# Unsplit fp32 products for three adjacency tiles per block in the first row of pass 1, with the x and u loads cut so that block 0 starts early

A Trainium2 kernel in raw Bass, reviewed for correctness before it was run.

## The reference

~~~python
import numpy as np
import jax
import jax.numpy as jnp
def _softmax(x, axis=-1):
    return jax.nn.softmax(x, axis=axis)
def _gelu(x):
    return jax.nn.gelu(x, approximate=True)
def _silu(x):
    return jax.nn.silu(x)
def _sigmoid(x):
    return jax.nn.sigmoid(x)
def _layernorm(x, axis=-1, eps=1e-05):
    m = jnp.mean(x, axis=axis, keepdims=True)
    v = jnp.var(x, axis=axis, keepdims=True)
    return (x - m) / jnp.sqrt(v + eps)
def _scatter_add(tgt, idx, src, axis=0):
    return tgt.at[idx].add(src)
def _segment_sum(src, seg, n):
    return jax.ops.segment_sum(src, seg, n)
kernel_name = 'mk_adj_preln_d4_adj_r2_d5c449'
def setup_inputs(seed: int=0):
    np.random.seed(seed)
    _w = jnp.asarray
    def _rec_inputs():
        import jax
        import jax.numpy as jnp
        _gk = jax.random.key(seed)
        x = -0.000929 + 1 * jax.random.normal(jax.random.fold_in(_gk, 1), (8192, 64), jnp.float32)
        _a = jax.random.bernoulli(jax.random.fold_in(_gk, 2), 0.000244141, (8192, 8192))
        _a = jnp.logical_or(_a, jnp.eye(8192, dtype=bool))
        _af = _a.astype(jnp.float32)
        _af = _af * jax.random.uniform(jax.random.fold_in(_gk, 3), (8192, 8192), jnp.float32, 0.05, 1)
        adj = _af
        return (x, adj)
    x, adj = _rec_inputs()
    def _L0_gnn_setup():
        import jax, jax.numpy as jnp
        import numpy as np
        P_DROP = 0.1
        key = jax.random.key(seed)
        k1, k2, k3 = jax.random.split(key, 3)
        N, D = (8192, 64)
        x = jax.random.normal(k1, (N, D), dtype=jnp.float32)
        adj = jax.random.uniform(k2, (N, N), dtype=jnp.float32)
        u = jax.random.uniform(k3, (N, D), dtype=jnp.float32)
        return {'x': x, 'adj': adj, 'u': u}
    _L0_gnn_all = _L0_gnn_setup()
    _L0_gnn_in = {k: v for k, v in _L0_gnn_all.items() if k in ('u',)}
    del _L0_gnn_all
    def _L1_gnn_setup():
        import jax, jax.numpy as jnp
        import numpy as np
        N = 8192
        D_IN = 64
        D_OUT = 64
        EDGE_P = 0.002
        key = jax.random.key(seed)
        kx, ka, kw = jax.random.split(key, 3)
        X = jax.random.normal(kx, (N, D_IN), dtype=jnp.float32)
        adj = (jax.random.uniform(ka, (N, N)) < EDGE_P).astype(jnp.float32)
        W = jax.random.normal(kw, (D_OUT, 2 * D_IN), dtype=jnp.float32) * (1.0 / np.sqrt(2 * D_IN))
        return {'X': X, 'adj': adj, 'W': W}
    _L1_gnn_all = _L1_gnn_setup()
    _L1_gnn_in = {k: v for k, v in _L1_gnn_all.items() if k in ('W',)}
    del _L1_gnn_all
    def _L2_gnn_setup():
        import jax, jax.numpy as jnp
        import numpy as np
        N = 5000
        DIM = 64
        F_CONST = 1.0
        B_CONST = 0.1
        R_CONST = 0.01
        key = jax.random.key(seed)
        k1, k2 = jax.random.split(key)
        t = jnp.zeros((1,), dtype=jnp.float32)
        x = jax.random.uniform(k1, (N, DIM), dtype=jnp.float32)
        A = jax.random.uniform(k2, (N, N), dtype=jnp.float32)
        return {'t': t, 'x': x, 'A': A}
    _L2_gnn_all = _L2_gnn_setup()
    _L2_gnn_in = {k: v for k, v in _L2_gnn_all.items() if k in ('t',)}
    del _L2_gnn_all
    def _L3_gnn_setup():
        import jax, jax.numpy as jnp
        import numpy as np
        N = 4096
        DIN = 64
        DH = 64
        DOUT = 64
        SPARSITY = 0.01
        key = jax.random.key(seed)
        ks = jax.random.split(key, 9)
        x = jax.random.normal(ks[0], (N, DIN), dtype=jnp.float32)
        A = (jax.random.uniform(ks[1], (N, N)) < SPARSITY).astype(jnp.float32)
        left_weights = jax.random.normal(ks[2], (N, N), dtype=jnp.float32)
        def lin(k, fan_in, fan_out):
            k1, k2 = jax.random.split(k)
            bound = 1.0 / np.sqrt(fan_in)
            W = jax.random.uniform(k1, (fan_out, fan_in), minval=-bound, maxval=bound, dtype=jnp.float32)
            b = jax.random.uniform(k2, (fan_out,), minval=-bound, maxval=bound, dtype=jnp.float32)
            return (W, b)
        W0, b0 = lin(ks[3], DIN, DH)
        W1, b1 = lin(ks[4], DH, DH)
        W2, b2 = lin(ks[5], DH, DOUT)
        return {'x': x, 'A': A, 'left_weights': left_weights, 'W0': W0, 'b0': b0, 'W1': W1, 'b1': b1, 'W2': W2, 'b2': b2}
    _L3_gnn_all = _L3_gnn_setup()
    _L3_gnn_in = {k: v for k, v in _L3_gnn_all.items() if k in ('W0', 'b0', 'W1', 'b1', 'W2', 'b2')}
    del _L3_gnn_all
    return {'x': x, 'adj': adj, 'L0_gnn_u': _L0_gnn_in['u'], 'L1_gnn_W': _L1_gnn_in['W'], 'L2_gnn_t': _L2_gnn_in['t'], 'L3_gnn_W0': _L3_gnn_in['W0'], 'L3_gnn_b0': _L3_gnn_in['b0'], 'L3_gnn_W1': _L3_gnn_in['W1'], 'L3_gnn_b1': _L3_gnn_in['b1'], 'L3_gnn_W2': _L3_gnn_in['W2'], 'L3_gnn_b2': _L3_gnn_in['b2']}
def reference(x, adj, L0_gnn_u, L1_gnn_W, L2_gnn_t, L3_gnn_W0, L3_gnn_b0, L3_gnn_W1, L3_gnn_b1, L3_gnn_W2, L3_gnn_b2):
    import jax
    import jax.numpy as jnp
    def _L0_gnn_ref(x, adj, u):
        import jax, jax.numpy as jnp
        import numpy as np
        P_DROP = 0.1
        keep = (u >= P_DROP).astype(x.dtype)
        x_drop = x * keep / (1.0 - P_DROP)
        return jnp.matmul(adj, x_drop)
    def _L1_gnn_ref(X, adj, W):
        import jax, jax.numpy as jnp
        import numpy as np
        N = 8192
        D_IN = 64
        D_OUT = 64
        EDGE_P = 0.002
        deg = jnp.sum(adj, axis=1, keepdims=True)
        nb_agg = adj @ X / jnp.maximum(deg, 1.0)
        X_cat = jnp.concatenate([X, nb_agg], axis=1)
        out = X_cat @ W.T
        return jax.nn.relu(out)
    def _L2_gnn_ref(t, x, A):
        import jax, jax.numpy as jnp
        import numpy as np
        N = 5000
        DIM = 64
        F_CONST = 1.0
        B_CONST = 0.1
        R_CONST = 0.01
        Ax = A @ x
        outer = R_CONST * jnp.sum(x * Ax, axis=1, keepdims=True)
        return F_CONST - B_CONST * x - outer
    def _L3_gnn_ref(x, A, left_weights, W0, b0, W1, b1, W2, b2):
        import jax, jax.numpy as jnp
        import numpy as np
        N = 4096
        DIN = 64
        DH = 64
        DOUT = 64
        SPARSITY = 0.01
        w = left_weights * A
        for W, b in ((W0, b0), (W1, b1), (W2, b2)):
            x = w @ x
            x = x @ W.T + b
        return x
    h = jnp.maximum(_layernorm(x, axis=-1), 0.0)
    x = x + _L0_gnn_ref(h, adj, L0_gnn_u)
    h = jnp.maximum(_layernorm(x, axis=-1), 0.0)
    x = x + _L1_gnn_ref(h, adj, L1_gnn_W)
    h = jnp.maximum(_layernorm(x, axis=-1), 0.0)
    x = x + _L2_gnn_ref(L2_gnn_t, h, adj)
    h = jnp.maximum(_layernorm(x, axis=-1), 0.0)
    x = x + _L3_gnn_ref(h, adj, adj, L3_gnn_W0, L3_gnn_b0, L3_gnn_W1, L3_gnn_b1, L3_gnn_W2, L3_gnn_b2)
    return x
_drawn_inputs = setup_inputs
def setup_inputs(seed=0):
    import zlib
    import numpy as np
    out = dict(_drawn_inputs(seed))
    spreads = {}
    factors = {}
    for name, (base, spread) in spreads.items():
        noise = np.random.default_rng([zlib.crc32(name.encode()), seed]).standard_normal(out[name].shape)
        drawn = base * np.exp(spread * noise) if base else spread * noise
        out[name] = jnp.asarray(drawn.astype(out[name].dtype))
    for name, factor in factors.items():
        out[name] = (out[name] * factor).astype(out[name].dtype)
    return out
~~~

## The kernel before

This version passed the check below.

~~~python
from contextlib import ExitStack
import concourse.bass as bass
from concourse import mybir
P = 128
N = 8192
D = 64
TILES = N // P
BT = 8
BLOCK = BT * P
BLOCKS = N // BLOCK
SUMS_POOL = (2, 6)
SUMS_DVE = (0, 3, 5)
ST = 4
CHUNK = 512
PASSES = 6
LINEAR = {2: 0, 4: 1, 5: 2, 6: 3}
NORM = {1: 0, 2: 1, 3: 2}
DIRECT = (3, 7)
SPLIT = [k for k in range(BT) if k not in DIRECT]
KEEP_FROM = 0.1
KEEP_SCALE = 1.0 / 0.9
EPS = 1e-5
TURN_H_AT, PE_AT = 0, 1
STEPS_AT = {1: (5, 6, 7), 2: (3, 4, 5), 3: (5, 6, 7), 4: (3, 4, 5), 5: (3, 4, 5), 6: (3, 4, 5)}
ALU = mybir.AluOpType
ACT = mybir.ActivationFunctionType
AX = mybir.AxisListType.X
F32 = mybir.dt.float32
F32R = mybir.dt.float32r
def bodies_before(s, r):
    if s == 1:
        return BLOCKS * r
    return BLOCKS * BLOCKS + (s - 2) * (BLOCKS * (BLOCKS + 1) // 2) + r * (r + 1) // 2
def squares_before(s, r):
    if s == 3:
        return r * (r - 1) // 2
    return BLOCKS * (BLOCKS - 1) // 2 + (s - 4) * (BLOCKS * (BLOCKS + 1) // 2) + r * (r + 1) // 2
def square_splits_before(s, r):
    return (s - 4) * (BLOCKS * (BLOCKS + 1) // 2) + r * (r + 1) // 2
def paired_before(r):
    return r * (r - 1) // 2
def static(r):
    return isinstance(r, int)
def in_register(eng, value, top=1 << 14):
    if static(value):
        return value
    return eng.snap(eng.to_reg(value), donate=True, min_val=0, max_val=top)
def place(eng, s, r):
    return r if s % 2 else in_register(eng, BLOCKS - 1 - r, BLOCKS - 1)
def row_blocks(eng, row):
    row(0, 0)
    with eng.Fori(0, BLOCKS // 2 - 1) as i:
        row(eng.snap(2 * i + 1), 1)
        row(eng.snap(2 * i + 2), 0)
    row(BLOCKS - 1, 1)
class Body:
    def __init__(self, s, g, b, c, q, rb, jb, j, paired, corner):
        self.s, self.rb, self.jb, self.j, self.paired, self.corner = s, rb, jb, j, paired, corner
        self.loaded = g
        self.squared = b
        self.split = c
        self.summed = q
def bodies(eng, s, r, run):
    g = bodies_before(s, r)
    b = squares_before(s, r) if s >= 3 else 0
    c = square_splits_before(s, r) if s >= 4 else 0
    q = paired_before(r) if s == 1 else 0
    g, b, c, q = [v if static(v) else eng.snap(v) for v in (g, b, c, q)]
    rb = place(eng, s, r)
    run(Body(s, g, b, c, q, rb, rb, r, False, True))
    if s == 1 and not (static(r) and r == BLOCKS - 1):
        with eng.Fori(r + 1, BLOCKS) as j:
            run(Body(s, (BLOCKS - 1) * r + j, 0, 0, q, rb, j, j, False, False))
    if not (static(r) and r == 0):
        with eng.Fori(0, r) as j:
            jb = place(eng, s, j)
            run(Body(s, (BLOCKS - 1) * r + BLOCKS + j if s == 1 else g + 1 + j,
                     b + j if s == 3 else b + 1 + j, c + 1 + j, q + j if s == 1 else 0, rb, jb, j, s < PASSES, False))
def half(s):
    return slice(0, D) if s % 2 else slice(D, 2 * D)
def build(nc, x_d, adj_d, u_d, w2_d, wl_d, eye_d, out_d):
    with ExitStack() as ctx:
        def sb(name, shape, dt=F32):
            return ctx.enter_context(nc.sbuf_tensor(name, shape, dt))
        def sem(name):
            return ctx.enter_context(nc.semaphore(name))
        adj = sb("adj", [P, BT, BLOCK])
        hi = sb("hi", [P, BT, BLOCK], F32R)
        lo = sb("lo", [P, BT, BLOCK], F32R)
        h = sb("h", [P, TILES, 2 * D])
        x = sb("x", [P, TILES, D])
        partial = sb("partial", [P, N])
        stat_two = sb("stat_two", [P, ST, 2, P], F32R)
        stat_one = sb("stat_one", [P, ST, 2, P], F32R)
        stat_raw = sb("stat_raw", [P, ST, P])
        tall = sb("tall", [P, BLOCK])
        lhs = sb("lhs", [P, BLOCK])
        w2 = sb("w2", [P, 2 * D])
        wl = sb("wl", [D + 1, 3, D])
        eye = sb("eye", [P, P])
        ones = sb("ones", [P, P], F32R)
        ones_raw = sb("ones_raw", [P, P])
        sum_pool = sb("sum_pool", [P, BLOCK])
        sum_dve = lhs
        zeros = sb("zeros", [P, P], F32R)
        xc = sb("xc", [P, BT, D])
        xsq = sb("xsq", [P, BT, D])
        degree_inv = sb("degree_inv", [P, TILES])
        rsum, mneg, vsum, var, std, r0, nt, rstd = [
            sb(name, [P, BT]) for name in ("rsum", "mneg", "vsum", "var", "std", "r0", "nt", "rstd")]
        ps = ctx.enter_context(nc.psum_tensor("ps", [P, 8 * CHUNK], F32))
        acc = [ps[:, 0:BLOCK], ps[:, BLOCK:2 * BLOCK]]
        one_acc, two_acc = acc
        degree = ps[:, 2 * BLOCK:3 * BLOCK]
        lin_two = ps[:, 2 * BLOCK:3 * BLOCK]
        lin = ps[:, 2 * BLOCK:2 * BLOCK + CHUNK]
        turned = ps[:, 3 * BLOCK:4 * BLOCK]
        adj_loaded = [sem(f"adj_loaded{k}") for k in range(BT)]
        x_loaded = sem("x_loaded")
        u_loaded = sem("u_loaded")
        weights_loaded = sem("weights_loaded")
        used = sem("used")
        copied = sem("copied")
        split = sem("split")
        squared = sem("squared")
        square_hi = sem("square_hi")
        square_split = sem("square_split")
        staged = sem("staged")
        stage_step = sem("stage_step")
        acc_taken_act = sem("acc_taken_act")
        acc_taken_dve = sem("acc_taken_dve")
        tall_half = sem("tall_half")
        h_copied = sem("h_copied")
        h_turned = sem("h_turned")
        tall_turned = sem("tall_turned")
        lhs_ready = sem("lhs_ready")
        lin_done = sem("lin_done")
        h_ready = sem("h_ready")
        added_pool = sem("added_pool")
        added_dve = sem("added_dve")
        degree_done = sem("degree_done")
        var_ready = sem("var_ready")
        std_ready = sem("std_ready")
        step = sem("step")
        out_ready = sem("out_ready")
        stored = sem("stored")
        def row_done(s, r):
            return BT * bodies_before(s, r + 1) + BT
        def cols(rb):
            return bass.ds(rb * BLOCK, BLOCK)
        def before(s, r):
            if static(r) and r == 0:
                return (s - 1, BLOCKS - 1, 1)
            return (s, r - 1, None)
        block = ctx.enter_context(nc.Block())
        @block.sync
        def _(sp):
            def load(o):
                for k in range(BT):
                    tile = in_register(sp, o.rb * TILES + o.jb * BT + k, BLOCKS * TILES - 1)
                    free = BT * o.loaded + k + 1
                    if o.s <= 2:
                        before = o.summed if o.s == 1 else paired_before(BLOCKS)
                        slots, added = (SUMS_POOL, added_pool) if k in SUMS_POOL else (SUMS_DVE, added_dve)
                        sums = in_register(sp, len(slots) * before + slots.index(k) + 1) if k in slots else None
                        sp.wait_ge(split, free)
                        if k in slots and (o.s == 1 or static(o.j) and o.j == 0 and o.corner):
                            sp.wait_ge(added, sums)
                    elif o.s == 3 or o.s == 4 and static(o.j) and o.j == 0 and o.corner or k in DIRECT:
                        sp.wait_ge(used, free)
                    else:
                        sp.wait_ge(square_split, len(SPLIT) * o.split + SPLIT.index(k) + 1)
                    sp.dma_start(adj[:, k, :], adj_d[tile]).then_inc(adj_loaded[k], 16)
            for s in range(1, PASSES + 1):
                row_blocks(sp, lambda r, parity, s=s: bodies(sp, s, r, load))
        @block.gpsimd
        def _(pool):
            def stage(o):
                s, own = o.s, half(o.s)
                pool.sem_clear(stage_step)
                if s == 1 and not o.paired:
                    if static(o.rb) and o.rb == 0:
                        pool.wait_ge(h_ready, o.j + 1)
                elif o.corner and static(o.j) and o.j == 0:
                    pool.wait_ge(h_ready, BLOCKS * s)
                elif o.paired:
                    pool.wait_ge(h_ready, BLOCKS * s + o.j + 1)
                steps = 0
                for k in range(BT):
                    pool.wait_ge(used, BT * o.loaded + BT - ST + k + 1)
                    tile = h[:, bass.ds(o.jb * BT + k, 1), :].rearrange("p a c -> p (a c)")
                    if s >= 4 and k in DIRECT:
                        nc.gpsimd.tensor_copy(stat_raw[:, k % ST, :] if o.paired else stat_raw[:, k % ST, own],
                                              tile if o.paired else tile[:, own]).then_inc(staged, 1)
                        continue
                    if s == 3:
                        src, a, b = tile[:, own], stat_two[:, k % ST, 0, 0:D], stat_two[:, k % ST, 0, D:2 * D]
                    elif o.paired:
                        src, a, b = tile, stat_two[:, k % ST, 0, :], stat_two[:, k % ST, 1, :]
                    else:
                        src, a, b = tile[:, own], stat_one[:, k % ST, 0, own], stat_one[:, k % ST, 1, own]
                    nc.gpsimd.tensor_copy(a, src).then_inc(stage_step, 1)
                    steps += 1
                    if s == 3 and o.paired:
                        nc.gpsimd.tensor_copy(stat_raw[:, k % ST, :], tile).then_inc(stage_step, 1)
                        steps += 1
                    pool.wait_ge(stage_step, steps)
                    nc.gpsimd.tensor_tensor(b, src, a.bitcast(F32), ALU.subtract).then_inc(staged, 1)
                    if s == 1 and o.paired and k in SUMS_POOL:
                        pool.wait_ge(adj_loaded[k], 16 * o.loaded + 16)
                        pool.wait_ge(acc_taken_dve, o.rb)
                        pool.wait_ge(added_pool, len(SUMS_POOL) * (o.summed + 1) + SUMS_POOL.index(k))
                        nc.gpsimd.tensor_tensor(sum_pool[:, :], sum_pool[:, :], adj[:, k, :],
                                                ALU.add).then_inc(added_pool, 1)
            def fill(half_tiles, value):
                nc.gpsimd.memset(half_tiles.bitcast(F32), value).then_inc(stage_step, 1)
            for s in range(1, PASSES + 1):
                if s in (1, 2, 5, 6):
                    pool.sem_clear(stage_step)
                    other = half(s + 1)
                    if s > 1:
                        pool.wait_ge(used, row_done(s - 1, BLOCKS - 1))
                    fill(stat_one[:, :, 0, other], 1.0 if s == 1 else 0.0)
                    fill(stat_one[:, :, 1, other], 0.0)
                    pool.wait_ge(stage_step, 2)
                row_blocks(pool, lambda r, parity, s=s: bodies(pool, s, r, stage))
            for r in range(BLOCKS):
                rb = place(pool, PASSES, r)
                pool.wait_ge(out_ready, r + 1)
                pool.dma_start(out_d[:, rb * BT:rb * BT + BT, :], x[:, rb * BT:rb * BT + BT, :]).then_inc(stored, 16)
            pool.wait_ge(stored, 16 * BLOCKS)
        @block.tensor
        def _(pe):
            def products(out, st, k, moving, start=False):
                for m in moving:
                    for c in range(0, BLOCK, CHUNK):
                        last = nc.tensor.matmul(out[:, c:c + CHUNK], st, m[:, k, c:c + CHUNK], start=start, stop=False,
                                                skip_group_check=True)
                    start = False
                return last
            def clear(out, whole):
                for c in range(0, BLOCK, P if whole else CHUNK):
                    nc.tensor.matmul(out[:, c:c + P], zeros[:, :], zeros[:, :], start=c % CHUNK == 0, stop=False,
                                     skip_group_check=True)
            def multiply(o, parity, steps):
                s, own = o.s, half(o.s)
                for k in range(BT):
                    pe.wait_ge(staged, BT * o.loaded + k + 1)
                    start = o.corner and k == 0
                    if s <= 3:
                        pe.wait_ge(split, BT * o.loaded + BT + k + 1)
                    elif k in DIRECT:
                        pe.wait_ge(squared, BT * o.squared + k + 1)
                    else:
                        pe.wait_ge(square_split, len(SPLIT) * o.split + len(SPLIT) + SPLIT.index(k) + 1)
                    if s == 3:
                        last = products(one_acc, stat_two[:, k % ST, 0, :], k, (hi, lo), start)
                        if o.paired:
                            pe.wait_ge(squared, BT * o.squared + k + 1)
                            last = products(two_acc, stat_raw[:, k % ST, :], k, (adj,))
                    elif s >= 4 and k in DIRECT:
                        if o.paired:
                            last = products(acc[parity], stat_raw[:, k % ST, :], k, (adj,))
                        else:
                            last = products(acc[parity][own, :], stat_raw[:, k % ST, own], k, (adj,))
                    else:
                        out = acc[parity] if s > 1 else two_acc if o.paired else one_acc
                        st = stat_two if o.paired else stat_one
                        products(out, st[:, k % ST, 0, :], k, (hi, lo), start)
                        last = products(out, st[:, k % ST, 1, :], k, (hi,))
                        if s == 1 and o.paired and k not in SUMS_POOL + SUMS_DVE:
                            last = products(degree, ones[:, :], k, (hi, lo))
                    last.then_inc(used, 1)
                    for do in steps.get(k, ()):
                        do()
            def turn_h(r):
                pe.wait_ge(h_copied, r + 1)
                pe.wait_ge(tall_half, BLOCKS + r)
                for t in range(BT):
                    last = nc.tensor.transpose(turned[:, t * P:(t + 1) * P], lhs[:, t * P:(t + 1) * P], eye[:, :])
                last.then_inc(h_turned, 1)
            def turn_sums(s, r):
                pe.wait_ge(acc_taken_dve, (s - 1) * BLOCKS + r + 1)
                pe.wait_ge(tall_half, (s - 1) * BLOCKS + r + 1)
                for t in range(BT):
                    last = nc.tensor.transpose(turned[:, t * P:(t + 1) * P], tall[:, t * P:(t + 1) * P], eye[:, :])
                last.then_inc(tall_turned, 1)
            def linear(s, r):
                w, to, n = (w2[:, :], lin_two, 2 * D) if s == 2 else (wl[:, LINEAR[s] - 1, :], lin, D)
                src = tall[:, :] if s == 2 else lhs[0:D + 1, :]
                if s > 2:
                    pe.wait_ge(acc_taken_dve, BLOCKS * (s - 1) + r + 1)
                else:
                    pe.wait_ge(lhs_ready, r + 1)
                    pe.wait_ge(tall_half, BLOCKS + r + 1)
                for t in range(BT):
                    last = nc.tensor.matmul(to[:, t * n:(t + 1) * n], src[:, t * P:(t + 1) * P], w, start=True, stop=True)
                last.then_inc(lin_done, 1)
            def steps_behind(s, r):
                if s in (1, 3):
                    return {PE_AT: [lambda: turn_sums(s, r)]}
                if s == 2:
                    return {TURN_H_AT: [lambda: turn_h(r)], PE_AT: [lambda: linear(s, r)]}
                return {PE_AT: [lambda: linear(s, r)]}
            pe.wait_ge(used, BT)
            pe.wait_ge(split, BT)
            pe.wait_ge(weights_loaded, 48)
            for s in range(1, PASSES + 1):
                def row(r, parity, s=s):
                    first = static(r) and r == 0
                    rows = BLOCKS * (s - 1) + r
                    if s > 1 or not first:
                        ago = 0 if s in (1, 3) or first else 1
                        pe.wait_ge(acc_taken_dve, rows - ago)
                        if s not in (2, 3, PASSES) or first and s != 3:
                            pe.wait_ge(acc_taken_act, rows - ago - (BLOCKS if s > 2 else 0))
                        elif s == 3 and not first:
                            pe.wait_ge(acc_taken_act, BLOCKS + r)
                    if s in (1, 3):
                        clear(two_acc, first)
                    if s == 1:
                        clear(degree, first)
                    behind = {} if first else steps_behind(*before(s, r)[:2])
                    bodies(pe, s, r, lambda o: multiply(o, parity, behind if o.corner else {}))
                    if s == 1 and not first:
                        pe.wait_ge(added_pool, len(SUMS_POOL) * (paired_before(r + 1) + 1))
                        pe.wait_ge(added_dve, len(SUMS_DVE) * (paired_before(r + 1) + 1))
                        products(degree, ones_raw[:, :], 0, (sum_pool[:, :].unsqueeze(1),
                                                             sum_dve[:, :].unsqueeze(1))).then_inc(degree_done, 1)
                row_blocks(pe, row)
                for do in [do for _, dos in sorted(steps_behind(s, BLOCKS - 1).items()) for do in dos]:
                    do()
        @block.scalar
        def _(act):
            act.dma_start(x[:, :, :], x_d).then_inc(x_loaded, 16)
            act.dma_start(partial[:, 0:TILES * D].rearrange("p (t d) -> p t d", d=D), u_d).then_inc(u_loaded, 16)
            act.dma_start(w2[:, :], w2_d).then_inc(weights_loaded, 16)
            act.dma_start(wl[:, :, :], wl_d).then_inc(weights_loaded, 16)
            act.dma_start(eye[:, :], eye_d).then_inc(weights_loaded, 16)
            def root(n):
                act.wait_ge(var_ready, n + 1)
                nc.scalar.activation(std[:, :], var[:, :], ACT.Sqrt).then_inc(std_ready, 1)
            def square(o, k):
                nc.scalar.activation(adj[:, k, :], adj[:, k, :], ACT.Square).then_inc(squared, 1)
            def square_behind(o, k):
                act.wait_ge(split, BT * o.loaded + BT + k + 1)
                square(o, k)
            def prepare(o, steps):
                s = o.s
                if s == 1 and static(o.rb) and o.rb == 0:
                    root(o.j)
                for k in range(BT):
                    act.wait_ge(adj_loaded[k], 16 * o.loaded + 16)
                    if s <= 3:
                        act.wait_ge(used, BT * o.loaded + k + 1)
                        nc.scalar.activation(hi[:, k, :], adj[:, k, :], ACT.Copy).then_inc(copied, 1)
                        if s == 3 and o.paired and k >= 1:
                            square_behind(o, k - 1)
                    else:
                        square(o, k)
                    for do in steps.get(k, ()):
                        do()
                if s == 3 and o.paired:
                    square_behind(o, BT - 1)
            def take(s, r, parity):
                rb = place(act, s, r)
                done = in_register(act, row_done(s, r))
                to = partial[half(s + 1), cols(rb)]
                n = (BLOCKS if s == 2 else 2 * BLOCKS) + r
                if s == 2:
                    act.wait_ge(h_turned, r + 1)
                    nc.scalar.activation(tall[D:2 * D, :], turned[D:2 * D, :], ACT.Copy).then_inc(tall_half, 1)
                    return
                act.wait_ge(used, done)
                if s == 1:
                    nc.scalar.activation(tall[:, :], one_acc, ACT.Copy).then_inc(tall_half, 1)
                    nc.scalar.activation(to, two_acc[half(2), :], ACT.Copy).then_inc(acc_taken_act, 1)
                elif s == 3:
                    nc.scalar.activation(tall[D:2 * D, :], one_acc[D:2 * D, :], ACT.Copy).then_inc(tall_half, 1)
                    nc.scalar.activation(to, two_acc[half(4), :], ACT.Copy).then_inc(acc_taken_act, 1)
                elif s < PASSES:
                    nc.scalar.activation(to, acc[parity][half(s + 1), :], ACT.Copy).then_inc(acc_taken_act, 1)
            def copy_h(r):
                rb = place(act, 2, r)
                act.wait_ge(h_ready, 2 * BLOCKS)
                act.wait_ge(tall_half, BLOCKS + r)
                nc.scalar.activation(lhs[:, :].rearrange("p (t c) -> p t c", t=BT), h[:, bass.ds(rb * BT, BT), :],
                                     ACT.Copy).then_inc(h_copied, 1)
            def steps_behind(s, r, parity):
                steps = {}
                if s == 2:
                    steps[TURN_H_AT] = [lambda: copy_h(r)]
                steps.setdefault(STEPS_AT[s][0], []).append(lambda: take(s, r, parity))
                if s in NORM:
                    steps.setdefault(STEPS_AT[s][2], []).append(lambda: root(BLOCKS * (1 + NORM[s]) + r))
                return steps
            for s in range(1, PASSES + 1):
                def row(r, parity, s=s):
                    behind = {}
                    if s > 1 or not (static(r) and r == 0):
                        behind = steps_behind(*before(s, r)[:2], 1 - parity)
                    bodies(act, s, r, lambda o: prepare(o, behind if o.corner else {}))
                row_blocks(act, row)
        @block.vector
        def _(dve):
            count = [0]
            def begin():
                dve.sem_clear(step)
                count[0] = 0
            def link(ins):
                count[0] += 1
                ins.then_inc(step, 1)
                dve.wait_ge(step, count[0])
            def wide(v):
                return v[:, :].unsqueeze(2).broadcast_to([P, BT, D])
            def norm_begin(xb):
                link(nc.vector.tensor_reduce(rsum[:, :], xb, AX, ALU.add))
                link(nc.vector.tensor_scalar(mneg[:, :], rsum[:, :], -1.0 / D, None, ALU.mult))
                link(nc.vector.tensor_tensor(xc[:, :, :], xb, wide(mneg), ALU.add))
                link(nc.vector.tensor_tensor(xsq[:, :, :], xc[:, :, :], xc[:, :, :], ALU.mult))
                link(nc.vector.tensor_reduce(vsum[:, :], xsq[:, :, :], AX, ALU.add))
                nc.vector.tensor_scalar(var[:, :], vsum[:, :], 1.0 / D, EPS, ALU.mult, ALU.add).then_inc(var_ready, 1)
            def norm_end(n, hb, keep=None):
                dve.wait_ge(std_ready, n + 1)
                link(nc.vector.reciprocal(r0[:, :], std[:, :]))
                link(nc.vector.tensor_tensor(nt[:, :], r0[:, :], r0[:, :], ALU.mult))
                link(nc.vector.tensor_tensor(nt[:, :], nt[:, :], var[:, :], ALU.mult))
                link(nc.vector.tensor_scalar(nt[:, :], nt[:, :], -0.5, 1.5, ALU.mult, ALU.add))
                link(nc.vector.tensor_tensor(rstd[:, :], r0[:, :], nt[:, :], ALU.mult))
                if keep is None:
                    nc.vector.scalar_tensor_tensor(hb, xc[:, :, :], 0.0, wide(rstd), ALU.max,
                                                   ALU.mult).then_inc(h_ready, 1)
                    return
                link(nc.vector.scalar_tensor_tensor(xsq[:, :, :], xc[:, :, :], 0.0, wide(rstd), ALU.max, ALU.mult))
                link(nc.vector.tensor_scalar(xc[:, :, :], keep, KEEP_FROM, KEEP_SCALE, ALU.is_ge, ALU.mult))
                nc.vector.tensor_tensor(hb, xsq[:, :, :], xc[:, :, :], ALU.mult).then_inc(h_ready, 1)
            nc.vector.memset(zeros[:, :].bitcast(F32), 0.0).then_inc(used, BT)
            nc.vector.memset(ones[:, :].bitcast(F32), 1.0).then_inc(split, BT)
            nc.vector.memset(ones_raw[:, :], 1.0).then_inc(square_split, len(SPLIT))
            dve.wait_ge(square_split, len(SPLIT))
            dve.sem_inc(added_pool, len(SUMS_POOL))
            dve.sem_inc(added_dve, len(SUMS_DVE))
            dve.sem_inc(degree_done, 1)
            dve.wait_ge(x_loaded, 16)
            dve.wait_ge(u_loaded, 16)
            def prepare(o, steps):
                s = o.s
                if s == 1 and static(o.rb) and o.rb == 0:
                    begin()
                    norm_begin(x[:, bass.ds(o.j * BT, BT), :])
                    norm_end(o.j, h[:, bass.ds(o.j * BT, BT), half(1)],
                             keep=partial[:, bass.ds(o.j * BT * D, BT * D)].rearrange("p (t d) -> p t d", d=D))
                for k in range(BT):
                    if s <= 3:
                        dve.wait_ge(copied, BT * o.loaded + k + 1)
                        nc.vector.tensor_tensor(lo[:, k, :], adj[:, k, :], hi[:, k, :].bitcast(F32),
                                                ALU.subtract).then_inc(split, 1)
                        if s == 1 and o.paired and k in SUMS_DVE:
                            dve.wait_ge(added_dve, len(SUMS_DVE) * (o.summed + 1) + SUMS_DVE.index(k))
                            nc.vector.tensor_tensor(sum_dve[:, :], sum_dve[:, :], adj[:, k, :],
                                                    ALU.add).then_inc(added_dve, 1)
                    elif k in SPLIT:
                        n = len(SPLIT) * o.split + SPLIT.index(k) + 1
                        dve.wait_ge(squared, BT * o.squared + k + 1)
                        dve.wait_ge(used, BT * o.loaded + k + 1)
                        nc.vector.tensor_scalar(hi[:, k, :], adj[:, k, :], 1.0, None, ALU.mult).then_inc(square_hi, 1)
                        dve.wait_ge(square_hi, n)
                        nc.vector.tensor_tensor(lo[:, k, :], adj[:, k, :], hi[:, k, :].bitcast(F32),
                                                ALU.subtract).then_inc(square_split, 1)
                    for do in steps.get(k, ()):
                        do()
            def steps_behind(s, r, parity):
                def names():
                    rb = place(dve, s, r)
                    tiles = bass.ds(rb * BT, BT)
                    return rb, x[:, tiles, :], h[:, tiles, half(s)], h[:, tiles, half(s + 1)]
                def take():
                    rb = place(dve, s, r)
                    own = partial[half(s), cols(rb)]
                    begin()
                    dve.wait_ge(used, row_done(s, r))
                    if s == 1:
                        dve.wait_ge(tall_half, r + 1)
                        dve.wait_ge(degree_done, r + 1)
                        nc.vector.memset(sum_pool[:, :], 0.0)
                        nc.vector.memset(sum_dve[:, :], 0.0)
                        link(nc.vector.tensor_tensor(tall[0:D, :], tall[0:D, :], two_acc[0:D, :], ALU.add))
                        nc.vector.tensor_tensor(tall[D:2 * D, :], tall[D:2 * D, :], degree[D:2 * D, :],
                                                ALU.add).then_inc(acc_taken_dve, 1)
                    elif s == 2:
                        nc.vector.tensor_tensor(tall[0:D, :], acc[parity][half(2), :], own,
                                                ALU.add).then_inc(lhs_ready, 1)
                        nc.vector.tensor_scalar(partial[half(3), cols(rb)], acc[parity][half(3), :], 1.0, None,
                                                ALU.mult).then_inc(acc_taken_dve, 1)
                    elif s == 3:
                        if static(r):
                            dve.wait_ge(h_turned, BLOCKS)
                            link(nc.vector.memset(lhs[D:D + 1, :], 1.0))
                        nc.vector.tensor_tensor(tall[0:D, :], one_acc[0:D, :], own, ALU.add).then_inc(acc_taken_dve, 1)
                    else:
                        nc.vector.tensor_tensor(lhs[0:D, :], acc[parity][half(s), :], own,
                                                ALU.add).then_inc(acc_taken_dve, 1)
                def middle():
                    rb, xb, own, nxt = names()
                    tiles = bass.ds(rb * BT, BT)
                    sums = turned.rearrange("p (t c) -> p t c", t=BT)
                    lint = lin.rearrange("p (t c) -> p t c", t=BT)
                    if s == 1:
                        dve.wait_ge(tall_turned, r + 1)
                        link(nc.vector.tensor_tensor(xb, sums[:, :, 0:D], xb, ALU.add))
                        link(nc.vector.tensor_scalar(degree_inv[:, tiles].unsqueeze(2), sums[:, :, D:D + 1], 1.0, None,
                                                     ALU.max))
                        link(nc.vector.reciprocal(degree_inv[:, tiles], degree_inv[:, tiles]))
                        norm_begin(xb)
                    elif s == 2:
                        dve.wait_ge(lin_done, r + 1)
                        two = lin_two.rearrange("p (t c) -> p t c", t=BT)
                        link(nc.vector.tensor_tensor(xc[:, :, :], two[:, :, 0:D],
                                                     degree_inv[:, tiles].unsqueeze(2).broadcast_to([P, BT, D]), ALU.mult))
                        link(nc.vector.tensor_tensor(xc[:, :, :], two[:, :, D:2 * D], xc[:, :, :], ALU.add))
                        link(nc.vector.scalar_tensor_tensor(xb, xc[:, :, :], 0.0, xb, ALU.max, ALU.add))
                        norm_begin(xb)
                    elif s == 3:
                        dve.wait_ge(tall_turned, BLOCKS + r + 1)
                        link(nc.vector.tensor_reduce(xc[:, :, :], turned.rearrange("p (t a c) -> p t c a", t=BT, a=2),
                                                     AX, ALU.add))
                        link(nc.vector.tensor_tensor(xsq[:, :, :], xc[:, :, :], own, ALU.mult))
                        link(nc.vector.tensor_reduce(rsum[:, :], xsq[:, :, :], AX, ALU.add))
                        link(nc.vector.tensor_scalar(mneg[:, :], rsum[:, :], -0.01, 1.0, ALU.mult, ALU.add))
                        link(nc.vector.scalar_tensor_tensor(xb, own, -0.1, xb, ALU.mult, ALU.add))
                        link(nc.vector.tensor_tensor(xb, xb, wide(mneg), ALU.add))
                        norm_begin(xb)
                    elif s < PASSES:
                        dve.wait_ge(lin_done, LINEAR[s] * BLOCKS + r + 1)
                        nc.vector.tensor_scalar(nxt, lint, 1.0, None, ALU.mult).then_inc(h_ready, 1)
                    else:
                        dve.wait_ge(lin_done, LINEAR[s] * BLOCKS + r + 1)
                        nc.vector.tensor_tensor(xb, lint, xb, ALU.add).then_inc(out_ready, 1)
                def end():
                    rb, xb, own, nxt = names()
                    norm_end(BLOCKS * (1 + NORM[s]) + r, nxt)
                steps = {}
                for at, do in zip(STEPS_AT[s], (take, middle, end) if s in NORM else (take, middle)):
                    steps.setdefault(at, []).append(do)
                return steps
            for s in range(1, PASSES + 1):
                def row(r, parity, s=s):
                    behind = {}
                    if s > 1 or not (static(r) and r == 0):
                        behind = steps_behind(*before(s, r)[:2], 1 - parity)
                    bodies(dve, s, r, lambda o: prepare(o, behind if o.corner else {}))
                row_blocks(dve, row)
            for _, dos in sorted(steps_behind(PASSES, BLOCKS - 1, 1).items()):
                for do in dos:
                    do()
def kernel(x, adj, L0_gnn_u, L1_gnn_W, L2_gnn_t, L3_gnn_W0, L3_gnn_b0, L3_gnn_W1, L3_gnn_b1, L3_gnn_W2, L3_gnn_b2):
    import numpy as np
    import concourse.bacc as bacc
    from concourse.bass_utils import run_bass_kernel_spmd
    def rows_on_partitions(a):
        return np.ascontiguousarray(np.asarray(a).reshape(TILES, P, D).transpose(1, 0, 2))
    weights = [(L3_gnn_W0, L3_gnn_b0), (L3_gnn_W1, L3_gnn_b1), (L3_gnn_W2, L3_gnn_b2)]
    w2 = np.zeros((2 * D, 2 * D), np.float32)
    w2[0:D, 0:D] = np.asarray(L1_gnn_W)[:, D:].T
    w2[D:, D:] = np.asarray(L1_gnn_W)[:, 0:D].T
    arrays = {
        "x_in": rows_on_partitions(x),
        "adj_in": np.ascontiguousarray(np.asarray(adj).reshape(BLOCKS, BLOCK, TILES, P).transpose(0, 2, 3, 1)).reshape(
            BLOCKS * TILES, P, BLOCK),
        "u_in": rows_on_partitions(L0_gnn_u),
        "w2_in": w2,
        "wl_in": np.ascontiguousarray(np.stack([np.concatenate([np.asarray(w).T, np.asarray(b)[None, :]], axis=0)
                                                for w, b in weights], axis=1)),
        "eye_in": np.eye(P, dtype=np.float32),
    }
    nc = bacc.Bacc("TRN2", target_bir_lowering=False, num_devices=1)
    aps = [nc.dram_tensor(name, a.shape, mybir.dt.from_np(a.dtype), kind="ExternalInput").ap()
           for name, a in arrays.items()]
    out = nc.dram_tensor("out", (P, TILES, D), F32, kind="ExternalOutput").ap()
    build(nc, *aps, out)
    r = run_bass_kernel_spmd(nc, [arrays], core_ids=[0])
    return np.ascontiguousarray(r.results[0]["out"].transpose(1, 0, 2)).reshape(N, D)
~~~

## The change

The first row of pass 1 is held up by the layer norms on the Vector engine and by the hi/lo split of every adjacency tile. The change takes tiles 2, 4 and 6 of each block in that row out of the split and multiplies raw fp32 `adj` by a raw fp32 stationary in `stat_raw`, whose other half is set to ones so that degrees still accumulate. The counts of `copied` and `split` stay aligned because the next split tile increments by two. The x and u loads are cut in two, so the norm of block 0 can start once its own small part has landed.

~~~diff
--- before.py
+++ after.py
@@ -16,8 +16,9 @@
 LINEAR = {2: 0, 4: 1, 5: 2, 6: 3}
 NORM = {1: 0, 2: 1, 3: 2}
 DIRECT = (3, 7)
 SPLIT = [k for k in range(BT) if k not in DIRECT]
+DIRECT_FIRST = (2, 4, 6)
 KEEP_FROM = 0.1
 KEEP_SCALE = 1.0 / 0.9
 EPS = 1e-5
 TURN_H_AT, PE_AT = 0, 1
@@ -59,8 +60,11 @@
         self.loaded = g
         self.squared = b
         self.split = c
         self.summed = q
+        self.first = s == 1 and static(rb) and rb == 0
+    def counts(self, k):
+        return 2 if self.first and k - 1 in DIRECT_FIRST else 1
 def bodies(eng, s, r, run):
     g = bodies_before(s, r)
     b = squares_before(s, r) if s >= 3 else 0
     c = square_splits_before(s, r) if s >= 4 else 0
@@ -115,8 +119,9 @@
         lin_two = ps[:, 2 * BLOCK:3 * BLOCK]
         lin = ps[:, 2 * BLOCK:2 * BLOCK + CHUNK]
         turned = ps[:, 3 * BLOCK:4 * BLOCK]
         adj_loaded = [sem(f"adj_loaded{k}") for k in range(BT)]
+        first_loaded = sem("first_loaded")
         x_loaded = sem("x_loaded")
         u_loaded = sem("u_loaded")
         weights_loaded = sem("weights_loaded")
         used = sem("used")
@@ -162,9 +167,12 @@
                     if o.s <= 2:
                         before = o.summed if o.s == 1 else paired_before(BLOCKS)
                         slots, added = (SUMS_POOL, added_pool) if k in SUMS_POOL else (SUMS_DVE, added_dve)
                         sums = in_register(sp, len(slots) * before + slots.index(k) + 1) if k in slots else None
-                        sp.wait_ge(split, free)
+                        if k in DIRECT_FIRST and o.s == 1 and (o.first or o.corner):
+                            sp.wait_ge(used, free)
+                        else:
+                            sp.wait_ge(split, free)
                         if k in slots and (o.s == 1 or static(o.j) and o.j == 0 and o.corner):
                             sp.wait_ge(added, sums)
                     elif o.s == 3 or o.s == 4 and static(o.j) and o.j == 0 and o.corner or k in DIRECT:
                         sp.wait_ge(used, free)
@@ -188,8 +196,11 @@
                 steps = 0
                 for k in range(BT):
                     pool.wait_ge(used, BT * o.loaded + BT - ST + k + 1)
                     tile = h[:, bass.ds(o.jb * BT + k, 1), :].rearrange("p a c -> p (a c)")
+                    if o.first and k in DIRECT_FIRST:
+                        nc.gpsimd.tensor_copy(stat_raw[:, k % ST, own], tile[:, own]).then_inc(staged, 1)
+                        continue
                     if s >= 4 and k in DIRECT:
                         nc.gpsimd.tensor_copy(stat_raw[:, k % ST, :] if o.paired else stat_raw[:, k % ST, own],
                                               tile if o.paired else tile[:, own]).then_inc(staged, 1)
                         continue
@@ -221,9 +232,11 @@
                     if s > 1:
                         pool.wait_ge(used, row_done(s - 1, BLOCKS - 1))
                     fill(stat_one[:, :, 0, other], 1.0 if s == 1 else 0.0)
                     fill(stat_one[:, :, 1, other], 0.0)
-                    pool.wait_ge(stage_step, 2)
+                    if s == 1:
+                        nc.gpsimd.memset(stat_raw[:, :, other], 1.0).then_inc(stage_step, 1)
+                    pool.wait_ge(stage_step, 3 if s == 1 else 2)
                 row_blocks(pool, lambda r, parity, s=s: bodies(pool, s, r, stage))
             for r in range(BLOCKS):
                 rb = place(pool, PASSES, r)
                 pool.wait_ge(out_ready, r + 1)
@@ -246,9 +259,11 @@
                 s, own = o.s, half(o.s)
                 for k in range(BT):
                     pe.wait_ge(staged, BT * o.loaded + k + 1)
                     start = o.corner and k == 0
-                    if s <= 3:
+                    if o.first and k in DIRECT_FIRST:
+                        pe.wait_ge(adj_loaded[k], 16 * o.loaded + 16)
+                    elif s <= 3:
                         pe.wait_ge(split, BT * o.loaded + BT + k + 1)
                     elif k in DIRECT:
                         pe.wait_ge(squared, BT * o.squared + k + 1)
                     else:
@@ -257,8 +272,10 @@
                         last = products(one_acc, stat_two[:, k % ST, 0, :], k, (hi, lo), start)
                         if o.paired:
                             pe.wait_ge(squared, BT * o.squared + k + 1)
                             last = products(two_acc, stat_raw[:, k % ST, :], k, (adj,))
+                    elif o.first and k in DIRECT_FIRST:
+                        last = products(one_acc, stat_raw[:, k % ST, :], k, (adj,))
                     elif s >= 4 and k in DIRECT:
                         if o.paired:
                             last = products(acc[parity], stat_raw[:, k % ST, :], k, (adj,))
                         else:
@@ -331,10 +348,13 @@
                 for do in [do for _, dos in sorted(steps_behind(s, BLOCKS - 1).items()) for do in dos]:
                     do()
         @block.scalar
         def _(act):
-            act.dma_start(x[:, :, :], x_d).then_inc(x_loaded, 16)
-            act.dma_start(partial[:, 0:TILES * D].rearrange("p (t d) -> p t d", d=D), u_d).then_inc(u_loaded, 16)
+            u = partial[:, 0:TILES * D].rearrange("p (t d) -> p t d", d=D)
+            act.dma_start(x[:, 0:BT, :], x_d[:, 0:BT, :]).then_inc(first_loaded, 16)
+            act.dma_start(u[:, 0:BT, :], u_d[:, 0:BT, :]).then_inc(first_loaded, 16)
+            act.dma_start(x[:, BT:, :], x_d[:, BT:, :]).then_inc(x_loaded, 16)
+            act.dma_start(u[:, BT:, :], u_d[:, BT:, :]).then_inc(u_loaded, 16)
             act.dma_start(w2[:, :], w2_d).then_inc(weights_loaded, 16)
             act.dma_start(wl[:, :, :], wl_d).then_inc(weights_loaded, 16)
             act.dma_start(eye[:, :], eye_d).then_inc(weights_loaded, 16)
             def root(n):
@@ -350,11 +370,13 @@
                 if s == 1 and static(o.rb) and o.rb == 0:
                     root(o.j)
                 for k in range(BT):
                     act.wait_ge(adj_loaded[k], 16 * o.loaded + 16)
+                    if o.first and k in DIRECT_FIRST:
+                        continue
                     if s <= 3:
                         act.wait_ge(used, BT * o.loaded + k + 1)
-                        nc.scalar.activation(hi[:, k, :], adj[:, k, :], ACT.Copy).then_inc(copied, 1)
+                        nc.scalar.activation(hi[:, k, :], adj[:, k, :], ACT.Copy).then_inc(copied, o.counts(k))
                         if s == 3 and o.paired and k >= 1:
                             square_behind(o, k - 1)
                     else:
                         square(o, k)
@@ -440,22 +462,27 @@
             dve.wait_ge(square_split, len(SPLIT))
             dve.sem_inc(added_pool, len(SUMS_POOL))
             dve.sem_inc(added_dve, len(SUMS_DVE))
             dve.sem_inc(degree_done, 1)
-            dve.wait_ge(x_loaded, 16)
-            dve.wait_ge(u_loaded, 16)
             def prepare(o, steps):
                 s = o.s
                 if s == 1 and static(o.rb) and o.rb == 0:
                     begin()
+                    if o.corner:
+                        dve.wait_ge(first_loaded, 32)
+                    else:
+                        dve.wait_ge(x_loaded, 16)
+                        dve.wait_ge(u_loaded, 16)
                     norm_begin(x[:, bass.ds(o.j * BT, BT), :])
                     norm_end(o.j, h[:, bass.ds(o.j * BT, BT), half(1)],
                              keep=partial[:, bass.ds(o.j * BT * D, BT * D)].rearrange("p (t d) -> p t d", d=D))
                 for k in range(BT):
+                    if o.first and k in DIRECT_FIRST:
+                        continue
                     if s <= 3:
                         dve.wait_ge(copied, BT * o.loaded + k + 1)
                         nc.vector.tensor_tensor(lo[:, k, :], adj[:, k, :], hi[:, k, :].bitcast(F32),
-                                                ALU.subtract).then_inc(split, 1)
+                                                ALU.subtract).then_inc(split, o.counts(k))
                         if s == 1 and o.paired and k in SUMS_DVE:
                             dve.wait_ge(added_dve, len(SUMS_DVE) * (o.summed + 1) + SUMS_DVE.index(k))
                             nc.vector.tensor_tensor(sum_dve[:, :], sum_dve[:, :], adj[:, k, :],
                                                     ALU.add).then_inc(added_dve, 1)
~~~

## The check

The check is the build for the chip, then a run in the instruction-level simulator with its race detector on. The run must end, and the outputs must be finite and agree with the reference within bounds. The ways it can end:

A. it passes
B. a data race: two accesses to the same memory (SBUF, PSUM or DRAM) that nothing orders, a PSUM bank conflict among them
C. a semaphore race: a wait that different increments can meet, or an increment or clear that is not ordered with a wait and can change what the wait sees
D. deadlock or hang: instructions wait on each other for ever, whether the build finds the cycle, the simulator stops, or the run times out
E. NaN or inf turns up in an output or on the way
F. wrong values: finite, but they differ from the reference by more than the check allows
G. a read of memory that was never written or still holds another tile's data, or an access out of bounds
H. the build refuses the kernel: no space, an operand or instruction that the hardware rules do not allow, or a check of the builder such as low-precision accumulation
I. the chip stops the program with an error

## The review, before the run

**Scope of the new path.** `self.first` needs a static `rb` equal to 0 in pass 1. That selects the eight bodies of row 0: the corner plus `Fori(1, 8)`, all unpaired. Row 7 is also static but fails `rb == 0`. On ACT and DVE the `continue` also skips `steps.get(k)`, but `behind` is `{}` for row 0, so nothing is lost.

**`copied` and `split` counts.** In a first-row body the increments are k=0:1, 1:1, 3:2, 5:2, 7:2, a total of 8. The running totals after k=3, 5 and 7 are 4, 6 and 8, which match the DVE wait `BT * o.loaded + k + 1`. They also match the PE wait, which adds the initial 8. Each semaphore keeps a single engine as its source after start-up. Increments above one already exist in `then_inc(used, BT)`.

**Reuse of `adj`: the place that deserves least trust.** The last reader of slots 2, 4 and 6 is now the PE, so `split` no longer guards a reload.
- SP waits on `used` when `o.first or o.corner`. For body g the target is 8g+k+1. The initial 8, plus 8(g-1), plus k+1 increments through tile (g-1, k), gives exactly that.
- The bodies that follow a direct body are g=1..7 (`first`) and g=8 (the corner of row 1, with a register `rb`). Both are covered.
- Corners of later rows also wait on `used`. This is stronger than `split`, since the PE waited on `split` before those products. The `added` waits remain.
- At g=0 the targets are at most 7, and the `zeros` memset gives 8.

**`adj_loaded` on the PE.** The target `16 * o.loaded + 16` is met by that body's DMA alone, because the next DMA into the slot follows the PE's own `used`. ACT keeps a wait for a skipped tile that is not ordered before the next load. The two DMAs are ordered with each other, so only the first can bring the count to that target.

**`stat_raw`.** The slots are 2, 0, 2. Pool waits for `used` of the tile four earlier: k=6 waits for (g,2), k=2 for (g-1,6), and k=4 for (g,0), which is past (g-1,4). The half `other` is set to 1.0 and waited for through `stage_step` 3 before any `staged`. The half `own` is copied after `h_ready`. All 128 columns are therefore written. Nothing in row 0 overwrites the ones, and pass 3 rewrites the slots before using them.

**`staged`.** There is one increment per tile, all from Pool in order. This is the pattern already used for `DIRECT` in passes 4 to 6. The direct tiles add no `stage_step`, and `steps` counts none.

**PSUM.** Tile 0 is split and carries `start`. Direct tiles accumulate into all of `one_acc` with `start=False`, 512 columns at a time. Mixing fp32 and fp32r products in one accumulator already happens in passes 4 to 6. Rows 64 to 127 still receive the sum of `adj`.

**Loads of x and u.** Two DMAs give `first_loaded` 32, and the wait is for the full 32. Blocks 1 to 7 wait for `x_loaded` and `u_loaded`, each raised once. ACT later writes `partial` over u only after `used` reaches the end of row 0. That follows every h of the row, and therefore both u loads.

**Deadlock.** SP loading (g,2) needs the PE at (g-1,2). That needs loads and splits of body g-1 up to tile 2, plus h of block g-1, which DVE makes at the start of body g-1. At the corner of row 1, SP needs only work of row 0 and the start-up increments, while the PE waits for the takes at k=5 of that corner. No cycle closes. ACT `root(j)` follows body j-1, which depends only on body j-2 of the PE.

**Build and numerics.** The fp32 operands and shapes match products already present. One semaphore is added. Unsplit fp32 products should not lose accuracy against hi/lo.

A 91%, B 3%, C 2%, D 1%, E 0.5%, F 1%, G 0.5%, H 0.8%, I 0.2%

Forecast: A

## The result

The version passed the check.

## An earlier try

An earlier version of this change failed with a semaphore race:

~~~text
SemaphoreRace: Activation (I-13392) increments semaphore 113:copied from 2 to 3 and is not ordered after DVE (I-15528)'s wait for it >= 1, which can be met by Activation (I-13387) (incremented it to 1) and also by this update: on hardware the wait may pass after either.
~~~

From that version to this one:

~~~diff
--- before.py
+++ after.py
@@ -62,6 +62,8 @@
         self.split = c
         self.summed = q
         self.first = s == 1 and static(rb) and rb == 0
+    def counts(self, k):
+        return 2 if self.first and k - 1 in DIRECT_FIRST else 1
 def bodies(eng, s, r, run):
     g = bodies_before(s, r)
     b = squares_before(s, r) if s >= 3 else 0
@@ -258,7 +260,9 @@
                 for k in range(BT):
                     pe.wait_ge(staged, BT * o.loaded + k + 1)
                     start = o.corner and k == 0
-                    if s <= 3:
+                    if o.first and k in DIRECT_FIRST:
+                        pe.wait_ge(adj_loaded[k], 16 * o.loaded + 16)
+                    elif s <= 3:
                         pe.wait_ge(split, BT * o.loaded + BT + k + 1)
                     elif k in DIRECT:
                         pe.wait_ge(squared, BT * o.squared + k + 1)
@@ -368,10 +372,10 @@
                 for k in range(BT):
                     act.wait_ge(adj_loaded[k], 16 * o.loaded + 16)
                     if o.first and k in DIRECT_FIRST:
-                        act.sem_inc(copied, 1)
-                    elif s <= 3:
+                        continue
+                    if s <= 3:
                         act.wait_ge(used, BT * o.loaded + k + 1)
-                        nc.scalar.activation(hi[:, k, :], adj[:, k, :], ACT.Copy).then_inc(copied, 1)
+                        nc.scalar.activation(hi[:, k, :], adj[:, k, :], ACT.Copy).then_inc(copied, o.counts(k))
                         if s == 3 and o.paired and k >= 1:
                             square_behind(o, k - 1)
                     else:
@@ -473,12 +477,11 @@
                              keep=partial[:, bass.ds(o.j * BT * D, BT * D)].rearrange("p (t d) -> p t d", d=D))
                 for k in range(BT):
                     if o.first and k in DIRECT_FIRST:
-                        dve.wait_ge(copied, BT * o.loaded + k + 1)
-                        dve.sem_inc(split, 1)
-                    elif s <= 3:
+                        continue
+                    if s <= 3:
                         dve.wait_ge(copied, BT * o.loaded + k + 1)
                         nc.vector.tensor_tensor(lo[:, k, :], adj[:, k, :], hi[:, k, :].bitcast(F32),
-                                                ALU.subtract).then_inc(split, 1)
+                                                ALU.subtract).then_inc(split, o.counts(k))
                         if s == 1 and o.paired and k in SUMS_DVE:
                             dve.wait_ge(added_dve, len(SUMS_DVE) * (o.summed + 1) + SUMS_DVE.index(k))
                             nc.vector.tensor_tensor(sum_dve[:, :], sum_dve[:, :], adj[:, k, :],
~~~

## Which parts matter

Each of these was run through the same check:

- the change without its part at lines 192 to 250 (from `if s >= 4 and k in DIRECT:`) of the kernel before: read memory that it had not written, or went out of bounds ("RuntimeError: Attempt to read data for sbuf tensor stat_raw (id: 14) accessed memory that's uninitialized")
- the change without its part at lines 261 to 336 (from `elif s >= 4 and k in DIRECT:`) of the kernel before: deadlocked ("DeadlockException: Deadlock detected! / simulate(): machine quiescent with 18 timeline(s) still parked — deadlock: /   core 0 I-13404: parked on SemWait { wait: SyncWait { sync_type: semaphore, id: 132, ant_name: Some("var_ready"), wait_mode: sem_ge_imm, wait_value: Some(1), wait_reg: None }, receive_overhead_ns: 8 }")
- the change without its part at lines 450 to 457 (from `norm_begin(x[:, bass.ds(o.j * BT, BT), :])`) of the kernel before: read memory that it had not written, or went out of bounds ("RuntimeError: Attempt to read data for sbuf tensor x (id: 10) accessed memory that's uninitialized")

## Why

**Counts of `copied` and `split`.** The earlier try decides this place. There, ACT raised `copied` for a skipped tile with `act.sem_inc(copied, 1)`, and the check stopped at an update of `copied` from 2 to 3. In the first body, tiles 0 and 1 raise it to 1 and 2 by their activations, so the third update is the `sem_inc` of tile 2.

That is an instruction of the sequencer. The page "PSUM — Partial Sum Buffer" of the Trainium skill says that such an instruction waits only for earlier work to be dispatched, not finished. It could therefore raise the count before tile 0's copy ended, and DVE's wait for 1 could pass with `hi` unwritten.

In this version only finished engine instructions raise the count. Tiles 0, 1, 3, 5 and 7 add 1, 1, 2, 2 and 2 through `then_inc(copied, o.counts(k))`. The totals are 1, 2, 4, 6 and 8, which are DVE's targets `BT * o.loaded + k + 1` at those tiles. `split` follows the same sums above its initial 8. The earlier try also had `dve.sem_inc(split, 1)`; the message shown names only `copied`.

**Reloading slots 2, 4 and 6.** In row 0 the PE is now the reader of the data in these slots, so SP waits `sp.wait_ge(used, free)`. For body g the target is 8g+k+1. The initial 8, the 8(g-1) of the earlier bodies and k+1 in body g-1 reach it exactly when tile k of body g-1 is done.

The corner of row 1 is body 8, where `first` is false because its `rb` is a register; `or o.corner` covers it. With the old `split` wait, slot 2 of body g would need 8g+3. `split` would pass that when tile 3's subtraction takes it from 8g+2 to 8g+4, which says nothing of the PE's read of tile 2. That variant was not run.

**`adj_loaded` with two waiters.** The PE waits `pe.wait_ge(adj_loaded[k], 16 * o.loaded + 16)`. The next DMA into the slot is issued only after the PE's `used` for that tile, so the updates come in a fixed order. ACT's own wait on a skipped tile can be met only by the first of them. The old `sem_inc` had no such order.

**`stat_raw`.** Pool copies `own` and raises `staged`; earlier it fills `other` with 1.0 and waits for 3 on `stage_step`. All 128 columns are then written. The run without lines 192 to 250 read `stat_raw` uninitialised. It dropped the copy, the fill and the PE's new wait together, so it shows that the stationary must be written but does not separate the three.

**The cut loads.** DVE waits `first_loaded` for 32, the full sum of its two DMAs, and then `x_loaded` and `u_loaded`. The run without lines 450 to 457 read `x` before it was written, since the old waits were gone and the new ones were missing.

The run without lines 261 to 336 restored the two whole loads, so nothing raised `first_loaded`. In DVE's code that wait stands before `norm_begin`, whose last instruction raises `var_ready`. In ACT's code `root(0)` stands before the first tile and waits for `var_ready` 1, the wait that the message prints. ACT thus waits for DVE, which waits for a semaphore nobody raises. This run says nothing of the PE's new product branch, which it dropped as well.

**Not settled.** No run isolates the SP wait, the fill of ones, the DVE `continue` or the PE's new wait. The pass shows the values within bounds, not how accuracy or time changed.

## On a chip

The version raises `copied` and `split` by 2 from compute instructions, while the page "Trainium Kernel Development and Optimization" of the Trainium skill gives 1 as the step of compute semaphores. The kernel before already used `then_inc(used, BT)`, but nothing shown ran either on a chip. Nothing shown measures whether the earlier start saves time there.

## The review in hindsight

The forecast was right. The step that decided it was the count of `copied` and `split`: "The running totals after k=3, 5 and 7 are 4, 6 and 8, which match the DVE wait". The count of `used` for the reload, with body 8 included, closed another place where a guard had changed.

One reason given was too weak: "Each semaphore keeps a single engine as its source after start-up." The earlier try also had ACT alone raising `copied`, and it raced, because one of the two kinds of update was a `sem_inc` of the sequencer. What orders these two counts in this version is that their updates in the bodies all sit on engine instructions that finish in order, so a later one cannot arrive first. The review compared the totals but did not ask which kind of instruction carries each increment. Its reading of ACT's spare `adj_loaded` wait did use the right argument, that the two DMAs are ordered with each other.

## What to carry to other kernels

When a change skips work that used to raise a semaphore, check both the running totals and what carries each increment. A stand-alone `sem_inc` is not ordered behind the engine's unfinished instructions, so mixing it with completion increments can let a wait pass early; folding the missing count into the next real instruction kept the order in the check here, though a compute step above 1 was not run on a chip. When a load is cut in pieces, check that each new semaphore is raised in full and that each reader waits for its own piece: one run hung and one read unwritten memory when one side was left out.
